# A change to a kernel

A Trainium2 kernel in raw Bass. Each change is traced through the code before it is run; then its result is given, and at the end why.

## The inputs

From the reference program:

~~~python
kernel_name = 'mk_audio_tower_d1_tok_audfeat4096_r4_b67b80'
~~~

The reference program's inputs, by name, type and shape:

~~~text
x: float32 [32, 256, 256]
L0_tok_W_proj: float32 [1024, 1024]
L0_tok_b_proj: float32 [1024]
L0_tok_ln_g: float32 [1024]
L0_tok_ln_b: float32 [1024]
L0_tok_W_wgen: float32 [1024, 40]
L0_tok_b_wgen: float32 [40]
L0_tok_W_ff: float32 [1024, 1024]
L0_tok_b_ff: float32 [1024]
L0_attn_w_qkv: float32 [1536, 1024]
L0_attn_b_qkv: float32 [1536]
L0_attn_w_o: float32 [1024, 512]
L0_attn_b_o: float32 [1024]
L0_ffn_up: float32 [16, 64, 256]
L0_ffn_down: float32 [16, 256, 64]
L0_ffn_perm: int32 [1024]
~~~

## The kernel

This version passes the check below. Parts that the changes do not touch are left out, as marked.

~~~python
import concourse.bass as bass
from concourse import mybir
from contextlib import ExitStack
BATCH, FRAMES, CHANNELS, STRIDE = 32, 256, 256, 4
SEQ = FRAMES // STRIDE
D = CHANNELS * STRIDE
TOKENS = BATCH * SEQ
P = 128
KB = D // P
N = 512
CH = TOKENS // N
TILES = N // P
TAPS, CONV_HEADS = 5, 8
LOGITS = TAPS * CONV_HEADS
PART = 512
HEAD = 64
PAIRS = PART // P
# ... lines 18 to 21 left out
B_PROJ, LN_G, LN_B, B_FF, B_O, B_Q, B_K, B_V, B_GEN = 0, 8, 16, 24, 32, 40, 44, 48, 52
VECS = 53
UNITS = TILES * CONV_HEADS
ROW = P + TAPS - 1
BAND = SEQ * (ROW + 1) + SEQ
def audio_tower(nc, x_t, w_proj, w_ff, w_gen, w_qkv_t, w_o_t, up, down, vecs, perm, *outs):
# ... lines 28 to 34 left out
    band_s = nc.dram_tensor("band_s", [CH, UNITS * BAND], F32, kind="Internal").ap()
    ctx = ExitStack()
    with ctx:
        base = (nc.sbuf_base + 63) // 64 * 64
        def place(name, shape, dt, at):
            return nc.alloc_sbuf_tensor_at(name, shape, dt, offset=base + at)
        def sem(name):
            return ctx.enter_context(nc.semaphore(name))
        KIB = 1024
        R1, R2, CONST = 0, 64 * KIB, 128 * KIB
        STAGE = CONST + 7 * KIB
        LNT = STAGE + 8 * KIB
        E = LNT + 10 * KIB
        ident = place("ident", [P, P], F32, CONST)
        fold = place("fold", [P, LOGITS], F32, CONST + 1792)
        mean_w = place("mean_w", [P, P], F32, CONST + 512)
# ... lines 51 to 65 left out
        stage = place("stage", [P, 4, N], F32, STAGE)
        wg_raw = place("wg_raw", [P, KB, LOGITS], F32, LNT + 6 * KIB)
        wgs = place("wgs", [P, KB, LOGITS], F32, LNT + 8 * KIB)
        c_bc = place("c_bc", [P, LOGITS], F32, CONST + 6688)
        ccol = place("ccol", [P, 1], F32, CONST + 6848)
        diagc = place("diagc", [P, LOGITS], F32, CONST + 6880)
        acc = place("acc", [P, N], F32, LNT)
# ... lines 73 to 78 stand in the diff
        xa_l = place("xa_l", [P, KB, N], F32R, E + 16 * KIB)
        xs = place("xs", [P, KB, N], F32, R2)
        ho = place("ho", [P, KB, N], F32, R2 + 16 * KIB)
        zero = place("zero", [P, UNITS * BAND // P], F32, R2 + 48 * KIB)
        mean_t = place("mean_t", [P, N], F32, E + 52 * KIB)
        db0 = place("db0", [P, KB, N], F32, R2 + 32 * KIB)
# ... lines 85 to 87 left out
        db_late = place("db_late", [P, KB, N], F32, R1)
# ... lines 89 to 93 left out
        ar = place("ar", [P, 2, N // 2], F32, E + 8 * KIB)
# ... lines 95 to 101 left out
        fo = [place(f"fo{i}", [P, N], F32, at)
              for i, at in enumerate((E + 50 * KIB, E + 52 * KIB, LNT + 2 * KIB, LNT + 4 * KIB))]
        sq0 = place("sq0", [P, 2, N], F32, E + 32 * KIB)
        dc = place("dc", [P, KB, N], F32, R1 + 16 * KIB)
# ... lines 106 to 115 stand in the diff
        pr = place("pr", [P, 2, N // 2], F32, E + 40 * KIB)
        pt = place("pt", [P, 2, N // 2], F32, E + 44 * KIB)
# ... lines 118 to 123 stand in the diff
        vs0 = place("vs0", [P, PAIRS, N], F32, LNT)
        h2 = [place(f"h2_{i}", [P, KB, N], F32, E + 32 * i * KIB) for i in range(2)]
        up_f = place("up_f", [P, KB, FF_MID], F32, R1)
        dn_f = place("dn_f", [P, KB * FFB, FF_IN], F32, R1 + 32 * KIB)
        gt = [place(f"gt{i}", [P, FFB, N], F32, at) for i, at in enumerate((R2, R1 + 40 * KIB))]
# ... lines 129 to 131 left out
        dd = place("dd", [P, KB, N], F32, R2 + 48 * KIB)
        mtd = [place(f"mtd{i}", [P, N], F32, at) for i, at in enumerate((E + 48 * KIB, R2 + 8 * KIB))]
        rtd = [place(f"rtd{i}", [P, N], F32, at) for i, at in enumerate((E + 50 * KIB, R2 + 10 * KIB))]
        bank = [ctx.enter_context(nc.psum_tensor(f"bank{i}", [P, N], F32)) for i in range(8)]
# ... lines 136 to 154 stand in the diff
        sm5, exp5, skewed = (sem(s) for s in ("sm5", "exp5", "skewed"))
        band_ld = [[sem(f"band_ld{n}{i}") for i in range(2)] for n in range(2)]
        yt_mm, at_mm, yt_ev, ar_ev = (
            sem(s) for s in ("yt_mm", "at_mm", "yt_ev", "ar_ev"))
        cv_mm, cv_hi, cv_lo, ff_mm, ff_ev, ff_add = (
            sem(s) for s in ("cv_mm", "cv_hi", "cv_lo", "ff_mm", "ff_ev", "ff_add"))
        res_ld = [sem(f"res_ld{i}") for i in range(2)]
        fo_st = [sem(f"fo_st{i}") for i in range(4)]
        c_ld, xc_sc, xc_hi, xc_lo, xc_used = (sem(s) for s in ("c_ld", "xc_sc", "xc_hi", "xc_lo", "xc_used"))
        v_mm, v_ev, qk_mm, q_ev, k_ev = (
            sem(s) for s in ("v_mm", "v_ev", "qk_mm", "q_ev", "k_ev"))
        s_mm, s_masked, s_max, s_sub, s_exp, s_sum, s_rec, s_norm = (
            sem(s) for s in ("s_mm", "s_masked", "s_max", "s_sub", "s_exp", "s_sum", "s_rec", "s_norm"))
        pt_mm, pt_ev, pv_mm, vo_ev, vo_st = (
            sem(s) for s in ("pt_mm", "pt_ev", "pv_mm", "vo_ev", "vo_st"))
        vs_ld, vs_hi, vs_lo, vs_used, o_mm, o_ev = (
            sem(s) for s in ("vs_ld", "vs_hi", "vs_lo", "vs_used", "o_mm", "o_ev"))
        o_ld = [[sem(f"o_ld{i}{g}") for g in range(2)] for i in range(2)]
# ... lines 173 to 193 left out
        def weight_units():
            units = []
            for half in range(2):
                for k in range(KB):
                    cols = slice(half * N, half * N + N)
                    units.append((w_proj[k * P:(k + 1) * P, cols], wp_h[:, k, cols], wp_l[:, k, cols], "v"))
            for half in range(2):
                for k in range(KB):
# ... lines 202 to 216 stand in the diff
        lo_before = [[sum(1 for u in units[:n] if u[3] == who) for n in range(len(units) + 1)] for who in "vg"]
        def one_seq(x, s):
            return x.rearrange("p (t s q) -> p s t q", s=2, q=SEQ)[:, s]
        def cv_out(n, h, s):
            return bank[cv_banks(n, h)[s]][:, 0:N // 2].rearrange("p (t q) -> p t q", q=SEQ)
        def wait_units(e, upto):
            if lo_before[0][upto]:
# ... lines 224 to 246 stand in the diff
        def split3(pe, o, w_hl, x_hl, start, stop):
            (wh, wl), (xh, xl) = w_hl, x_hl
# ... lines 249 to 251 left out
        def ln_sum_pool(g, L, blk):
            g.tensor_tensor(acc[:, :], blk(0), blk(1), ALU.add).then_inc(ln_sum, 1)
            for k in range(2, KB):
                since(g, ln_sum, L, 7, k - 1)
                g.tensor_tensor(acc[:, :], acc[:, :], blk(k), ALU.add).then_inc(ln_sum, 1)
        def ln_mean_pe(pe, L):
            since(pe, ln_sum, L, 7, 7)
            since(pe, ln_std, L - 1, 1, 1)
            pe.matmul(bank[LN_BANK][:, :], mean_w[:, :], acc[:, :], start=True, stop=True).then_inc(ln_mean, 1)
        def ln_center_dve(v, L, k, src, dst):
            if k == 0:
                since(v, ln_mean, L, 1, 1)
            v.tensor_tensor(dst, src, bank[LN_BANK][:, :], ALU.subtract).then_inc(ln_d, 1)
        def ln_square_act(act, L, k, d):
            since(act, ln_d, L, 8, k + 1)
            if k >= 2:
                since(act, ln_vac, L, 7, max(1, k - 2))
            act.activation(squares(L)[:, k % 2, :], d, ACT.Square).then_inc(ln_sq, 1)
        def squares(L):
            return sq0 if isinstance(L, int) and L in (CH - 1, CH) else sq
        def ln_var_add(g, L, k):
            since(g, ln_sq, L, 8, k + 1)
            if k > 1:
                since(g, ln_vac, L, 7, k - 1)
            t, at = (sq8, k) if L >= 3 * CH - 2 else (squares(L), k % 2)
            g.tensor_tensor(vacc[:, :], t[:, 0, :] if k == 1 else vacc[:, :], t[:, at, :],
                            ALU.add).then_inc(ln_vac, 1)
        def ln_var_pool(g, L):
            for k in range(1, KB):
                ln_var_add(g, L, k)
# ... lines 282 to 293 left out
        def stat_sum_pool(g, L, k, blk):
            if k > 1:
                since(g, ln_sum, L, 7, k - 1)
            g.tensor_tensor(acc[:, :], blk(0) if k == 1 else acc[:, :], blk(k), ALU.add).then_inc(ln_sum, 1)
        def stat_copy_act(act, L, S):
# ... lines 299 to 301 left out
            act.activation(mean_t[:, :], bank[LN_BANK][:, :], ACT.Copy).then_inc(st_copied, 1)
        def stat_center(e, L, S, k, src):
# ... lines 304 to 307 left out
            elif L < 3 * CH - 2 and k >= 2:
                since(e, ln_vac, L, 7, max(1, k - 2))
            dst = sq8[:, k, :] if L >= 3 * CH - 2 else sq[:, k % 2, :]
            e.tensor_tensor(dst, src, mean_t[:, :], ALU.subtract).then_inc(ln_d, 1)
        def stat_square_act(act, L, k):
# ... lines 313 to 321 stand in the diff
            for t in range(TILES):
                if L < CH:
                    tokens = vacc[:, t * P:(t + 1) * P]
                else:
                    tokens = vacc[:, :].rearrange("q (p t) -> q t p", t=TILES)[:, t, :]
                mm = pe.matmul(bank[b][:, t:t + 1], tokens, mean_w[:, 0:1],
                               start=True, stop=True)
            mm.then_inc(ln_var, 1)
        def stat_std_act(act, L, b=LN_BANK):
# ... lines 331 to 334 left out
            act.activation(rstd4[:, :], bank[b][:, 0:TILES], ACT.Sqrt, bias=eps[:, 0:1]).then_inc(ln_std, 1)
# ... lines 336 to 340 left out
        def _(sp):
# ... lines 342 to 346 left out
                    sp.dma_start(rows[:, :], perm).then_inc(const_ld, 16)
            for k in range(KB):
# ... lines 349 to 355 stand in the diff
            def a_load(c):
                for k in range(KB):
                    sp.wait_ge(a_lo, (c - 1) * KB + k + 1)
                    sp.dma_start(xs[:, k, :], x_t[k * P:(k + 1) * P, c * N:(c + 1) * N]).then_inc(a_ld[k], 16)
            def stat_store(S, i):
                if i == 0:
                    sp.wait_ge(st_copied, S + 1)
                    sp.dma_start(stat_s[S, 0:1, :], mean_t[0:1, :]).then_inc(mean_st, 16)
                else:
                    sp.wait_ge(ln_rstd, S + 1 if S < CH - 1 else S + CH + 2)
                    if S < CH - 1:
                        sp.dma_start(stat_s[S, 1].rearrange("(t p) -> p t", p=P), rstd4[:, :],
                                     allow_slow_non_contiguous=True).then_inc(rstd_st, 16)
                    else:
                        sp.dma_start(stat_s[S, 1].rearrange("(p t) -> p t", t=TILES), rstd4[:, :]).then_inc(rstd_st, 16)
            def a_store(c, g):
                sp.wait_ge(a_ev, c * KB + 4 * g + 4)
                sp.dma_start(h0_s[c, :, g * 4 * N:(g + 1) * 4 * N],
                             ho[:, 4 * g:4 * g + 4, :]).then_inc(a_st[g], 16)
# ... lines 375 to 381 stand in the diff
                sp.dma_start(db[n][:, :, :], h0_s[n]).then_inc(b_ld[n], 16)
                if n < CH - 1:
                    sp.wait_ge(mean_st, 16 * (n + 1))
                    sp.wait_ge(rstd_st, 16 * (n + 1))
                    if n > 0:
                        sp.wait_ge(y_scaled, KB * n)
                    sp.dma_start(mt[:, :], stat_s[n, 0].partition_broadcast(P)).then_inc(b_ld[n], 16)
# ... lines 389 to 395 stand in the diff
                    sp.dma_start(dst, wk5[s * SEQ:(s + 1) * SEQ, :, :]).then_inc(skewed, 16)
# ... lines 397 to 404 stand in the diff
                    sp.wait_ge(at_mm, n * KB)
                src = band_s[n].rearrange("(u n) -> u n", u=UNITS)[:, TAPS - 1:TAPS - 1 + SEQ * ROW]
                src = src.rearrange("(m a) (q n) -> a q m n", a=2, q=SEQ)[:, :, :, 0:P]
                dst = band0 if n == 0 else band
                for i in range(2):
                    part = slice(i * UNITS // 4, (i + 1) * UNITS // 4)
                    for a in range(2):
                        sp.dma_start(dst[a * SEQ:(a + 1) * SEQ, part, :], src[a][:, part, :])\
                          .then_inc(band_ld[n % 2][i], 16)
            for c in range(CH):
                if c + 1 < CH:
                    a_load(c + 1)
# ... lines 417 to 435 stand in the diff
                if 8 * c + m >= 2:
                    sp.wait_ge(ff_add, 8 * c + m - 1)
# ... lines 438 to 449 left out
            for c in range(CH):
                if c == 1:
                    b_load(2)
                    band_load(2)
                if c == 2:
                    band_skew(3)
# ... lines 456 to 475 stand in the diff
                elif c == 1:
                    sp.wait_ge(qk_mm, 8 * CH)
# ... lines 478 to 481 left out
            def h2_load(c):
                if c == 0:
                    sp.wait_ge(qk_mm, 8 * CH)
                elif c == 1:
                    sp.wait_ge(pv_mm, PAIRS * CH)
                else:
                    sp.wait_ge(ln_d, 8 * (2 * CH + c - 1))
# ... lines 489 to 494 left out
                sp.wait_ge(vo_ev, 8 * c + 2 * m + 2)
                sp.dma_start(vals_s[c, :, m * N:(m + 1) * N], vo[:, :]).then_inc(vo_st, 16)
# ... lines 497 to 503 stand in the diff
                        c_load(c + 2)
# ... lines 505 to 511 stand in the diff
            h2_load(1)
            for i in range(4):
# ... lines 514 to 519 left out
            def d_stat_load(n):
                sp.wait_ge(mean_st, 16 * (CH + n))
                sp.wait_ge(rstd_st, 16 * (CH + n))
# ... lines 523 to 552 left out
        def _(g):
# ... lines 554 to 572 left out
            g.memset(zero[:, :], 0.0).then_inc(zero_ok, 1)
            def a_sum(c, ks):
                for k in ks:
                    since(g, a_ev, c, 8, k + 1)
                    stat_sum_pool(g, c, k, lambda i: ho[:, i, :])
            g.wait_ge(masks_ok, 15)
# ... lines 579 to 584 stand in the diff
            def b_add(c, m):
                since(g, ff_ev, c, 8, m + 1)
                since(g, res_ld[m % 2], c, 64, 16 * (m // 2 + 1))
                g.tensor_tensor(fo[m % 4][:, :], fo[m % 4][:, :], res[:, m % 2, :], ALU.add).then_inc(ff_add, 1)
            def c_sum(n):
                since(g, c_ld, n, 16, 16)
# ... lines 591 to 598 stand in the diff
            for m in range(6):
                b_add(CH - 2, m)
            c_sum(0)
            for m in range(6, KB):
                b_add(CH - 2, m)
# ... lines 604 to 664 left out
        def _(act):
# ... lines 666 to 707 left out
            def y_base(n, k):
                since(act, y_scaled, n, 8, k + 1)
                act.activation(db[n][:, k, :], db[n][:, k, :], ACT.Identity,
                               bias=vec[:, LN_B + k:LN_B + k + 1]).then_inc(y_b, 1)
# ... lines 712 to 748 left out
            for u in range(U_FF, U_FF + 4):
                unit_hi(act, u)
            for h in range(CONV_HEADS + 1):
                if h < CONV_HEADS:
# ... lines 753 to 764 stand in the diff
                    last = lambda e: None
# ... lines 766 to 768 left out
            def xc_high(n, k):
                since(act, xc_sc, n, 8, k + 1)
                released(act, n - 1, k, KB, xc_used, qk_mm)
                act.activation(xc_h[:, k, :], dc[:, k, :], ACT.Copy).then_inc(xc_hi, 1)
# ... lines 773 to 778 stand in the diff
                    act.wait_ge(mean_st, 16 * (CH - 1))
# ... lines 780 to 788 left out
                if not ahead:
                    c_squares(0)
# ... lines 791 to 804 stand in the diff
                    c_std(0)
                    for k in range(KB):
# ... lines 807 to 812 stand in the diff
                    if h == CONV_HEADS:
# ... lines 814 to 819 stand in the diff
            b_step(CH - 1, False)
# ... lines 821 to 829 left out
            def c_pt(c, m, b=PT_BANK):
                since(act, pt_mm, c, PAIRS, m + 1)
                since(act, pv_mm, c, PAIRS, m)
                act.activation(pt[:, :, :], bank[b][:, :].rearrange("p (j n) -> p j n", j=2), ACT.Copy).then_inc(pt_ev, 1)
            def c_vals(c, m, banks=PV_BANK):
                since(act, pv_mm, c, PAIRS, m + 1)
                since(act, vo_st, c, 64, 16 * m)
                for s in range(2):
# ... lines 838 to 844 stand in the diff
                    since(act, v_mm, c, 4, t + 1)
                    since(act, pv_mm, c - 1, PAIRS, PAIRS)
                    act.activation(vv[:, t, :], bank[t][:, :], ACT.Copy).then_inc(v_ev, 1)
            def vs_high(c, ks):
                for k in ks:
                    since(act, vs_ld, c, 16, 16)
                    released(act, c - 1, k, PAIRS, vs_used, o_mm)
# ... lines 852 to 863 stand in the diff
                if ahead and later:
                    c_squares(c + 1)
# ... lines 866 to 872 stand in the diff
                        unit_hi(act, u)
                    vs_high(0, range(PAIRS))
                if ahead:
# ... lines 876 to 930 left out
        def _(v):
# ... lines 932 to 1023 left out
                        a_low(c + 1, k)
            y_prep(0)
# ... lines 1026 to 1032 stand in the diff
                    ins = v.tensor_tensor(one_seq(cv_l[:, h, :], s), cv_out(n, h, s),
                                          one_seq(cv_h[:, h, :].bitcast(F32), s), ALU.subtract)
                ins.then_inc(cv_lo, 1)
            for h in range(CONV_HEADS + 1):
                if h < CONV_HEADS:
# ... lines 1038 to 1056 stand in the diff
                    for k in range(KB):
                        v.tensor_tensor(db_late[:, k, :], db_late[:, k, :], rstd[:, :], ALU.mult).then_inc(xh_sc, 1)
                        if k > 0:
                            y_low(CH - 1, k - 1, db_late)
                    y_low(CH - 1, KB - 1, db_late)
# ... lines 1062 to 1078 left out
            def xc_low(n, k):
                since(v, xc_hi, n, 8, k + 1)
                since(v, xc_sc, n, 8, k + 1)
                v.tensor_tensor(xc_l[:, k, :], dc[:, k, :], xc_h[:, k, :].bitcast(F32),
                                ALU.subtract).then_inc(xc_lo, 1)
# ... lines 1084 to 1125 left out
            def o_low(c, ks):
                for k in ks:
                    since(v, vs_hi, c, 4, k + 1)
                    src = vs0 if c == 0 else vs
                    v.tensor_tensor(vs_l[:, k, :], src[:, k, :], vs_h[:, k, :].bitcast(F32),
                                    ALU.subtract).then_inc(vs_lo, 1)
            def c_step(c, ahead):
                later = not (isinstance(c, int) and c == 0)
# ... lines 1134 to 1143 left out
                else:
                    o_low(0, range(PAIRS))
                c_qk(c, 2)
# ... lines 1147 to 1155 stand in the diff
                    c_qk(c + 1, 0)
            chunks(v, 0, CH - 1, lambda c: c_step(c, True))
            c_step(CH - 1, False)
            def o_evac(c, ms):
                for m in ms:
                    v.wait_ge(o_ld[c % 2][m // 4], 16 * (c // 2 + 1))
                    v.wait_ge(o_mm, 8 * c + m + 1)
                    v.scalar_tensor_tensor(out=h2[c % 2][:, m, :], in0=bank[m][:, :],
                                           scalar=vec[:, B_O + m:B_O + m + 1], in1=h2[c % 2][:, m, :],
                                           op0=ALU.add, op1=ALU.add).then_inc(o_ev, 1)
            def o_sum(c):
                for m in range(SUM_SPLIT, KB):
                    v.wait_ge(o_ev, 8 * c + m + 1)
                    v.wait_ge(ln_sum, 7 * (2 * CH + c) + m - 1)
                    v.tensor_tensor(acc[:, :], acc[:, :], h2[c % 2][:, m, :], ALU.add).then_inc(ln_sum, 1)
# ... lines 1171 to 1222 left out
        def _(pe):
            def a_group(c, g, k):
# ... lines 1225 to 1234 left out
                for m in ms:
                    cols = slice(m * P, (m + 1) * P)
                    mm = split3(pe, bank[m][:, :], (wp_h[:, k, cols], wp_l[:, k, cols]),
# ... lines 1238 to 1242 left out
            def gate_weights():
# ... lines 1244 to 1247 left out
                for k in range(KB):
                    mm = pe.matmul(bank[7][0:LOGITS, 64:65], wg_raw[:, k, :], vec[:, LN_B + k:LN_B + k + 1],
# ... lines 1250 to 1276 left out
            def gate_block(n, k):
                since(pe, yr_lo, n, 8, k + 1)
                if k == 0 and n < CH - 1:
                    pe.wait_ge(a_ev, 8 * (n + 1))
                if k == 0 and n == CH - 1:
                    pe.wait_ge(ff_ev, 8)
                for whole in (True, False) if k == 0 else (False, True):
                    if whole:
                        mm = pe.matmul(bank[7][0:2 * LOGITS, :], wg[:, k, :, :], yr_h[:, k % 2, :],
                                       start=k == 0, stop=k == KB - 1)
                    else:
                        mm = pe.matmul(bank[7][0:LOGITS, :], wg[:, k, 0, :], yr_l[:, k % 2, :],
                                       start=False, stop=False)
                mm.then_inc(yr_used, 1)
            def gate_turn(n):
                since(pe, lg_ev, n, 1, 1)
                for t in range(TILES):
                    mm = pe.matmul(bank[7][:, t * LOGITS:(t + 1) * LOGITS],
# ... lines 1295 to 1305 stand in the diff
                    pe.wait_ge(yt_ev, 8 * n + h - 1)
                y, b = db[n], band0 if n == 0 else band
                for t in range(TILES):
                    mm = pe.transpose(bank[YT_BANKS[h % 2]][:, t * P:(t + 1) * P], y[:, h, t * P:(t + 1) * P],
                                      ident[:, :])
# ... lines 1311 to 1326 stand in the diff
                else:
                    pe.wait_ge(cv_lo, 8 * n + h)
                since(pe, yt_ev, n, 8, h + 1)
                since(pe, ar_ev, n, 8, h + 1)
                halves = [slice(SEQ * i, SEQ * i + SEQ) for i in range(2)]
                for t in range(TILES):
                    for f in range(2):
                        col = t * P + f * SEQ
                        for s in range(2):
                            mm = pe.matmul(bank[cv_banks(n, h)[s]][halves[f], t * SEQ:(t + 1) * SEQ],
                                           yt[halves[s], h % 2, col:col + SEQ],
                                           ar[halves[s], h % 2, t * SEQ:(t + 1) * SEQ], start=True, stop=True)
                mm.then_inc(cv_mm, 1)
            def ff_group(c, g, k):
# ... lines 1341 to 1343 left out
                if isinstance(c, int) and c == 0 and g < 2:
                    wait_units(pe, U_FF + KB * g + k + 1)
                for m in ms:
                    cols = slice(m * P, (m + 1) * P)
                    mm = split3(pe, bank[m][:, :], (wf_h[:, k, cols], wf_l[:, k, cols]),
# ... lines 1349 to 1359 stand in the diff
                    if not ahead and i == 1:
                        pe.wait_ge(ff_ev, 8 * (CH - 1))
                        ln_mean_pe(pe, CH)
                    if not ahead and i == 9:
                        ln_var_pe(pe, CH)
                    ff_group(c, i // KB, i % KB)
                    if c == 1 and 0 <= i - 5 < KB:
                        gate_block(LATE, i - 5)
                    if c == 1 and i == 14:
# ... lines 1369 to 1377 stand in the diff
                    pe.wait_ge(ff_ev, 8 * c)
                else:
# ... lines 1380 to 1388 left out
            turn(0, 0)
            for h in range(CONV_HEADS):
# ... lines 1391 to 1402 stand in the diff
                else:
                    since(pe, q_ev, c, 4, 1)
                    since(pe, k_ev, c, 4, 1)
                for k in range(KB):
                    since(pe, xc_lo, c, 8, k + 1)
                    if isinstance(c, int) and c == 0:
                        wait_units(pe, U_V + k + 1)
                    if beside and k == 4:
                        beside()
                    for t in ts:
                        cols = slice(t * P, (t + 1) * P)
                        mm = split3(pe, bank[t][:, :], (xc_h[:, k, cols], xc_l[:, k, cols]),
                                    (wv_h[:, k, :], wv_l[:, k, :]), k == 0, k == KB - 1)
                        if k == KB - 1:
# ... lines 1417 to 1422 stand in the diff
                    since(pe, q_ev, c - 1, 4, 4)
                    since(pe, k_ev, c - 1, 4, 4)
                cols = slice(m * P, (m + 1) * P)
                for k in range(KB):
                    if m == 0:
                        since(pe, xc_lo, c, 8, k + 1)
                        if first:
                            wait_units(pe, U_QK + 2 * k + 2)
                    for i, (wh, wl) in enumerate(((wq_h, wq_l), (wk_h, wk_l))):
                        mm = split3(pe, bank[i][:, :], (wh[:, k, cols], wl[:, k, cols]),
                                    (xc_h[:, k, :], xc_l[:, k, :]), k == 0, k == KB - 1)
                        if k == KB - 1:
                            mm.then_inc(qk_mm, 1)
                    if m == PAIRS - 1 and k < KB - 1:
                        mm.then_inc(xc_used, 1)
                    if beside and k == 3:
                        beside()
            def c_scores(c, m):
# ... lines 1441 to 1444 left out
                for u in range(TILES // 2):
                    for s in range(2):
                        for i in range(2):
                            at = (2 * u + i) * P + s * SEQ
                            for j in range(2):
                                mm = pe.matmul(bank[4 + j][halves[i], u * P + s * SEQ:u * P + (s + 1) * SEQ],
# ... lines 1451 to 1454 left out
            def c_turn(c, m, b=PT_BANK):
                for j in range(2):
# ... lines 1457 to 1461 left out
                    for u in range(TILES // 2):
                        at = j * N // 2 + u * P
                        mm = pe.transpose(bank[b][:, at:at + P], pr[:, j, u * P:(u + 1) * P], ident[:, :])
                mm.then_inc(pt_mm, 1)
            def c_mix(c, m, banks=PV_BANK):
# ... lines 1467 to 1470 left out
                for t in range(TILES):
                    for j in range(2):
                        col = m * P + j * HEAD
                        for s in range(2):
                            mm = pe.matmul(bank[banks[s]][halves[j], t * SEQ:(t + 1) * SEQ],
# ... lines 1476 to 1478 left out
            def c_step(c, ahead):
                later = not (isinstance(c, int) and c == 0)
# ... lines 1481 to 1547 left out
            def ff_up(c, a, blk):
# ... lines 1549 to 1551 left out
                cols = slice(blk * P, (blk + 1) * P)
                halves = [slice(FF_IN * j, FF_IN * (j + 1)) for j in range(2)]
                for j, r in enumerate(halves):
                    mm = pe.matmul(bank[2 * blk + j][:, :], up_f[r, a, cols], dd[r, a, :], start=True, stop=True)
# ... lines 1556 to 1570 left out
            for s in range(CH * KB):
# ... lines 1572 to 1578 left out
                    if s == VAR_AT[i]:
                        stat_var_pe(pe, 3 * CH - 2 + i, 2 * CH - 3 + i, FF_VAR_BANK)
# ... lines 1581 to 1587 stand in the diff
VAR_BANK = 3
# ... lines 1589 to 1594 stand in the diff
def kernel(**inputs):
    import numpy as np
# ... lines 1597 to 1599 left out
    def cols(v):
# ... lines 1601 to 1617 left out
    for name, v in arrays.items():
        v = np.ascontiguousarray(v)
        given[name] = v
        args.append(nc.dram_tensor(name, v.shape, mybir.dt.from_np(v.dtype), kind="ExternalInput").ap())
    for c in range(CH):
        args.append(nc.dram_tensor(f"out_{c}", (D, N), mybir.dt.float32, kind="ExternalOutput").ap())
# ... lines 1624 to 1627 left out
~~~

## The check

Each version is built for the chip and then run in the instruction-level simulator with its race detector on. The run must end, and the outputs must be finite and agree with the reference within bounds. A version can fail by a data race, a semaphore race, a deadlock, NaN or inf, wrong values, a read of memory that it has not written, or a refusal by the build. The simulator fills memory that was never written with NaN and refuses most reads of bytes that still belong to an earlier tile. The race detector takes semaphore waits and drains, with what follows from them, as order. Queue order serves between TensorE's matmuls and transposes, except in the row-tile case below; on another engine it does not order a compute instruction's write after an earlier compute instruction's read, whatever the distance. It also counts as data races, when nothing orders them, two engines on one PSUM bank and 32-partition quadrant, reads included; two matmuls from different row tiles of one tiling mode into one bank and quadrant; and two Pool instructions in which different Q7 cores both read or both write the same 16 partitions, the cores being counted from each operand's start partition. A wait on an engine's compute instruction covers its earlier compute instructions. Most reads of SBUF or PSUM bytes last written under another tensor's name are refused, padding included.

## Change 1, to the kernel above

~~~diff
--- before.py
+++ after.py
@@ -73,6 +73,7 @@
         sq = place("sq", [P, 2, N], F32, LNT + 2 * KIB)
         vacc = place("vacc", [P, N], F32, LNT + 6 * KIB)
         rstd = place("rstd", [P, N], F32, LNT + 8 * KIB)
+        mean3 = place("mean3", [P, N], F32, LNT + 8 * KIB)
         wp_h = place("wp_h", [P, KB, D], F32R, R1)
         wp_l = place("wp_l", [P, KB, D], F32R, R1 + 32 * KIB)
         xa_h = place("xa_h", [P, KB, N], F32R, E)
@@ -106,10 +107,13 @@
         vv = place("vv", [P, TILES, PART], F32, R1)
         wk_h = place("wk_h", [P, KB, PART], F32R, R1 + 32 * KIB)
         wk_l = place("wk_l", [P, KB, PART], F32R, R1 + 48 * KIB)
-        wv_h = place("wv_h", [P, KB, PART], F32R, R2)
-        wv_l = place("wv_l", [P, KB, PART], F32R, R2 + 16 * KIB)
-        wq_h = place("wq_h", [P, KB, PART], F32R, R2 + 32 * KIB)
-        wq_l = place("wq_l", [P, KB, PART], F32R, R2 + 48 * KIB)
+        wk_r = place("wk_r", [P, KB, PART], F32, R1 + 48 * KIB)
+        wv_l = place("wv_l", [P, KB, PART], F32R, R2)
+        wv_r = place("wv_r", [P, KB, PART], F32, R2)
+        wv_h = place("wv_h", [P, KB, PART], F32R, R2 + 16 * KIB)
+        wq_l = place("wq_l", [P, KB, PART], F32R, R2 + 32 * KIB)
+        wq_r = place("wq_r", [P, KB, PART], F32, R2 + 32 * KIB)
+        wq_h = place("wq_h", [P, KB, PART], F32R, R2 + 48 * KIB)
         xc_h = place("xc_h", [P, KB, N], F32R, E)
         xc_l = place("xc_l", [P, KB, N], F32R, E + 16 * KIB)
         qk = place("qk", [P, 2, N], F32, E + 32 * KIB)
@@ -118,6 +122,7 @@
         vo = place("vo", [P, N], F32, E + 52 * KIB)
         wo_h = place("wo_h", [P, PAIRS, D], F32R, R2)
         wo_l = place("wo_l", [P, PAIRS, D], F32R, R2 + 16 * KIB)
+        wo_r = place("wo_r", [P, PAIRS, D], F32, R2 + 16 * KIB)
         vs_h = place("vs_h", [P, PAIRS, N], F32R, R1 + 16 * KIB)
         vs_l = place("vs_l", [P, PAIRS, N], F32R, R1 + 24 * KIB)
         vs = place("vs", [P, PAIRS, N], F32, E + 16 * KIB)
@@ -136,19 +141,20 @@
         LN_BANK = 6
         const_ld = sem("const_ld")
         masks_ok = sem("masks_ok")
-        stage_ld = [sem(f"stage_ld{i}") for i in range(4)]
+        w_ld = [sem(f"w_ld{i}") for i in range(RAW)]
+        ff_used = sem("ff_used")
         w_hi = sem("w_hi")
         w_lo_v = sem("w_lo_v")
         w_lo_g = sem("w_lo_g")
         wg_ok = sem("wg_ok")
         wg_mm, wg_cent, wg_hi, wg_lo = sem("wg_mm"), sem("wg_cent"), sem("wg_hi"), sem("wg_lo")
-        zero_ok, band_zeroed = sem("zero_ok"), [sem(f"band_zeroed{c}") for c in range(CH)]
+        zero_ok, band_zeroed = sem("zero_ok"), sem("band_zeroed")
         a_ld = [sem(f"a_ld{k}") for k in range(KB)]
         a_hi, a_lo, a_used, a_mm, a_ev = (sem(s) for s in ("a_hi", "a_lo", "a_used", "a_mm", "a_ev"))
         a_st = [sem(f"a_st{g}") for g in range(2)]
         ln_sum, ln_vac, ln_mean, ln_d, ln_sq, ln_var, ln_std, ln_rstd = (
             sem(s) for s in ("ln_sum", "ln_vac", "ln_mean", "ln_d", "ln_sq", "ln_var", "ln_std", "ln_rstd"))
-        st_copied, mean_st, rstd_st = sem("st_copied"), sem("mean_st"), sem("rstd_st")
+        st_copied, mean_st, rstd_st, mean3_ok = sem("st_copied"), sem("mean_st"), sem("rstd_st"), sem("mean3_ok")
         b_ld, y_cent = [sem(f"b_ld{n}") for n in range(CH)], sem("y_cent")
         xh_sc, y_scaled, y_b, yr_hi, yr_lo, yr_used, lg_ev, lgt_mm = (
             sem(s) for s in ("xh_sc", "y_scaled", "y_b", "yr_hi", "yr_lo", "yr_used", "lg_ev", "lgt_mm"))
@@ -202,15 +208,18 @@
                     cols = slice(half * N, half * N + N)
                     units.append((w_ff[k * P:(k + 1) * P, cols], wf_h[:, k, cols], wf_l[:, k, cols], "g"))
             for k in range(KB):
-                units.append((w_qkv_t[k * P:(k + 1) * P, 2 * PART:3 * PART], wv_h[:, k, :], wv_l[:, k, :], "v"))
+                units.append((w_qkv_t[k * P:(k + 1) * P, 2 * PART:3 * PART], wv_h[:, k, :], wv_l[:, k, :], "v",
+                              wv_r[:, k, :], k // 2 + 1))
             for k in range(KB):
-                for col, h, l, who in ((0, wq_h, wq_l, "g" if k < 4 else "v"), (1, wk_h, wk_l, "v")):
+                for col, h, l, who, r, dead in ((0, wq_h, wq_l, "g" if k < 4 else "v", wq_r, k // 2 + 1),
+                                                (1, wk_h, wk_l, "v", wk_r, k + 1)):
                     units.append((w_qkv_t[k * P:(k + 1) * P, col * PART:(col + 1) * PART],
-                                  h[:, k, :], l[:, k, :], who))
+                                  h[:, k, :], l[:, k, :], who, r[:, k, :], dead))
             for half in range(2):
                 for k in range(PAIRS):
                     cols = slice(half * N, half * N + N)
-                    units.append((w_o_t[k * P:(k + 1) * P, cols], wo_h[:, k, cols], wo_l[:, k, cols], "g"))
+                    units.append((w_o_t[k * P:(k + 1) * P, cols], wo_h[:, k, cols], wo_l[:, k, cols], "g",
+                                  wo_r[:, k, cols], None))
             return units
         units = weight_units()
         U_PROJ, U_FF, U_V, U_QK, U_O, U_END = 0, 16, 32, 40, 56, 64
@@ -224,23 +233,42 @@
                 e.wait_ge(w_lo_v, lo_before[0][upto])
             if lo_before[1][upto]:
                 e.wait_ge(w_lo_g, lo_before[1][upto])
+        def raw_load(e, u):
+            src, _, _, _, raw, dead = units[u]
+            if dead is None:
+                e.wait_ge(v_mm, 4 * CH)
+            elif dead == KB:
+                e.wait_ge(ff_mm, 8 * CH)
+            else:
+                e.wait_ge(ff_used, dead)
+            if u - RAW >= U_V:
+                who = 0 if units[u - RAW][3] == "v" else 1
+                e.wait_ge((w_lo_v, w_lo_g)[who], lo_before[who][u - RAW + 1])
+            e.dma_start(raw, src).then_inc(w_ld[(u - U_V) % RAW], 16)
+        def unit_landed(e, u):
+            if u >= U_V:
+                i = (u - U_V) % RAW
+                e.wait_ge(w_ld[i], 16 * ((u - U_V) // RAW + 1 + (U_V // 4 if i < 4 else 0)))
+            else:
+                e.wait_ge(w_ld[u % 4], slot_count(u))
         def unit_load(e, u):
             if u >= 4:
                 who = 0 if units[u - 4][3] == "v" else 1
                 e.wait_ge((w_lo_v, w_lo_g)[who], lo_before[who][u - 3])
             src = units[u][0]
-            e.dma_start(stage[:, u % 4, :], src).then_inc(stage_ld[u % 4], 16)
+            e.dma_start(stage[:, u % 4, :], src).then_inc(w_ld[u % 4], 16)
         def slot_count(u):
             return 16 * (u // 4 + 1)
         def unit_views(u):
-            return stage[:, u % 4, :], units[u][1], units[u][2]
+            raw = units[u][4] if u >= U_V else stage[:, u % 4, :]
+            return raw, units[u][1], units[u][2]
         def unit_hi(act, u):
-            act.wait_ge(stage_ld[u % 4], slot_count(u))
+            unit_landed(act, u)
             st, h, _ = unit_views(u)
             act.activation(h, st, ACT.Copy).then_inc(w_hi, 1)
         def unit_lo(e, u):
             e.wait_ge(w_hi, u + 1)
-            e.wait_ge(stage_ld[u % 4], slot_count(u))
+            unit_landed(e, u)
             st, h, l = unit_views(u)
             e.tensor_tensor(l, st, h.bitcast(F32), ALU.subtract)\
              .then_inc(w_lo_v if units[u][3] == "v" else w_lo_g, 1)
@@ -313,9 +341,9 @@
             since(act, ln_d, L, 8, k + 1)
             d = sq8[:, k, :] if L >= 3 * CH - 2 else sq[:, k % 2, :]
             act.activation(d, d, ACT.Square).then_inc(ln_sq, 1)
-        def stat_mean_pe(pe, L):
+        def stat_mean_pe(pe, L, b=LN_BANK):
             since(pe, ln_sum, L, 7, 7)
-            pe.matmul(bank[LN_BANK][:, :], mean_w[:, :], acc[:, :], start=True, stop=True).then_inc(ln_mean, 1)
+            pe.matmul(bank[b][:, :], mean_w[:, :], acc[:, :], start=True, stop=True).then_inc(ln_mean, 1)
         def stat_var_pe(pe, L, S, b=LN_BANK):
             since(pe, ln_vac, L, 7, 7)
             since(pe, st_copied, S, 1, 1)
@@ -349,7 +377,7 @@
                 unit_load(sp, U_PROJ + KB + k)
             def band_zero(c):
                 sp.wait_ge(zero_ok, 1)
-                sp.dma_start(band_s[c].rearrange("(p n) -> p n", p=P), zero[:, :]).then_inc(band_zeroed[c], 16)
+                sp.dma_start(band_s[c].rearrange("(p n) -> p n", p=P), zero[:, :]).then_inc(band_zeroed, 16)
             band_zero(0)
             for u in range(U_FF, U_FF + 4):
                 unit_load(sp, u)
@@ -375,7 +403,7 @@
             def b_load(n):
                 for g in range(2):
                     sp.wait_ge(a_st[g], 16 * (n + 1))
-                if n in (1, 3):
+                if n == 1:
                     sp.wait_ge(a_mm, CH * KB)
                 elif n == 2:
                     sp.wait_ge(yt_mm, KB * n)
@@ -389,7 +417,7 @@
                     sp.dma_start(rt[:, :], stat_s[n, 1].partition_broadcast(P)).then_inc(b_ld[n], 16)
             def band_skew(n):
                 sp.wait_ge(sm5, n * 8 + 8)
-                sp.wait_ge(band_zeroed[n], 16)
+                sp.wait_ge(band_zeroed, 16 * min(n + 2, CH))
                 for s in range(2):
                     dst = band_s[n].rearrange("(u n) -> u n", u=UNITS)[:, s * SEQ:s * SEQ + SEQ * (ROW + 1)]
                     dst = dst.rearrange("u (q n) -> q u n", q=SEQ)[:, :, 0:TAPS]
@@ -397,8 +425,7 @@
             def band_load(n):
                 sp.wait_ge(skewed, 32 * (n + 1))
                 if n == 0:
-                    for c in range(CH):
-                        sp.wait_ge(band_zeroed[c], 16)
+                    sp.wait_ge(band_zeroed, 16 * CH)
                 elif n == 1:
                     sp.wait_ge(a_mm, CH * KB)
                 else:
@@ -417,19 +444,17 @@
                     band_zero(c + 1)
                 if c == CH - 1:
                     b_load(0)
+                    band_load(0)
                 if c > 0:
                     stat_store(c - 1, 0)
                     stat_store(c - 1, 1)
                     band_skew(c - 1)
-                if c == CH - 1:
-                    band_load(0)
                 a_store(c, 0)
                 a_store(c, 1)
             b_load(1)
             band_load(1)
             for u in range(U_FF + 4, U_FF + 12):
                 unit_load(sp, u)
-            b_load(3)
             for u in range(U_FF + 12, U_V):
                 unit_load(sp, u)
             def res_load(c, m):
@@ -456,20 +481,18 @@
                     band_load(3)
                 res_load(c, 0)
                 res_load(c, 1)
-                if c == CH - 1:
-                    for u in range(U_V, U_V + 4):
-                        unit_load(sp, u)
                 for m in range(KB):
+                    if c == CH - 1:
+                        for u in {4: range(U_V, U_QK), 6: range(U_QK, U_QK + 2), 7: range(U_QK + 2, U_QK + 4)}.get(m, ()):
+                            raw_load(sp, u)
                     ff_store(c, m)
                     if m == 5 and c == CH - 2:
                         c_load(0)
                     if m + 2 < KB:
                         res_load(c, m + 2)
-            for u in range(U_V + 4, U_QK + 8):
-                unit_load(sp, u)
+            for u in range(U_QK + 4, U_O):
+                raw_load(sp, u)
             c_load(1)
-            for u in range(U_QK + 8, U_O):
-                unit_load(sp, u)
             def vs_load(c):
                 if c == 0:
                     sp.wait_ge(xc_sc, 8 * CH)
@@ -497,7 +520,7 @@
             for c in range(CH):
                 if c + 1 == CH:
                     for u in range(U_O, U_O + 4):
-                        unit_load(sp, u)
+                        raw_load(sp, u)
                     vs_load(0)
                 for m in range(PAIRS):
                     if m == PAIRS - 1 and c + 2 < CH:
@@ -505,7 +528,7 @@
                     vo_store(c, m)
                     if c + 1 == CH and m == 0:
                         for u in range(U_O + 4, U_END):
-                            unit_load(sp, u)
+                            raw_load(sp, u)
                     if c + 1 == CH and m == 1:
                             h2_load(0)
             vs_load(1)
@@ -579,6 +602,7 @@
             for c in range(CH - 1):
                 a_sum(c, range(1, KB))
                 ln_var_pool(g, c)
+            a_sum(CH - 1, range(1, KB))
             g.wait_ge(at_mm, 8)
             for u in range(U_FF, U_V):
                 unit_lo(g, u)
@@ -591,8 +615,13 @@
                 ln_sum_pool(g, n + CH, lambda k: dc[:, k, :])
             for m in range(3):
                 b_add(0, m)
-            ln_var_pool(g, CH - 1)
-            for m in range(3, KB):
+            for k in range(1, 4):
+                ln_var_add(g, CH - 1, k)
+            for m in range(3, 6):
+                b_add(0, m)
+            for k in range(4, KB):
+                ln_var_add(g, CH - 1, k)
+            for m in range(6, KB):
                 b_add(0, m)
             for m in range(KB):
                 b_add(1, m)
@@ -753,12 +782,16 @@
                     turn_evac(0, h)
                 if h > 0:
                     conv_high(0, h - 1)
+                if h == MEAN_AFTER + 2:
+                    act.wait_ge(ln_mean, CH)
+                    act.activation(mean3[:, :], bank[MEAN_BANK][:, :], ACT.Copy).then_inc(mean3_ok, 1)
             for i in range(2):
                 act.wait_ge(a_st[i], 16 * CH)
             for u in range(U_FF + 4, U_FF + 8):
+                act.wait_ge(ln_d, 8 * (CH - 1) + u - U_FF - 3)
                 unit_hi(act, u)
-            def c_squares(n):
-                for k in range(KB):
+            def c_squares(n, ks=range(KB)):
+                for k in ks:
                     ln_square_act(act, n + CH, k, dc[:, k, :])
             def c_std(n):
                 if isinstance(n, int) and n == 0:
@@ -773,6 +806,7 @@
             def b_step(c, ahead):
                 first = c == 0
                 if first:
+                    act.wait_ge(ln_d, 8 * CH)
                     for k in range(KB):
                         y_base(1, k)
                         unit_hi(act, U_FF + 8 + k)
@@ -791,14 +825,11 @@
                 ff_relu(c, 0)
                 ff_relu(c, 1)
                 ff_relu(c, 2)
-                if first:
-                    for k in range(KB):
-                        ln_square_act(act, CH - 1, k, db_late[:, k, :])
                 if c == 1:
-                    for k in range(4):
-                        y_base(2, k)
+                    y_base(2, 0)
+                    y_base(2, 1)
                     gate_logits(CH - 1)
-                    for k in range(4, KB):
+                    for k in range(2, KB):
                         y_base(2, k)
                     gate_exp(CH - 1)
                 if not ahead:
@@ -807,6 +838,10 @@
                         xc_high(0, k)
                 for m in range(3, 6):
                     ff_relu(c, m)
+                if not ahead:
+                    for k in range(4):
+                        act.wait_ge(ff_used, 4 + k // 2 + 1)
+                        unit_hi(act, U_V + k)
                 for h in range(CONV_HEADS + 1):
                     if ahead and h < CONV_HEADS:
                         turn_evac(c + 1, h)
@@ -814,6 +849,8 @@
                         ff_relu(c, 6)
                     if ahead and h > 0:
                         conv_high(c + 1, h - 1)
+                    if first and h < CONV_HEADS:
+                        ln_square_act(act, CH - 1, h, db_late[:, LATE_ORDER[h], :])
                 ff_relu(c, 7)
             for c in range(CH - 1):
                 b_step(c, True)
@@ -838,7 +875,7 @@
                     act.activation(one_seq(vo[:, :], s),
                                    bank[banks[s]][:, 0:N // 2].rearrange("p (t q) -> p t q", q=SEQ), ACT.Identity,
                                    bias=vec[:, B_V + m:B_V + m + 1]).then_inc(vo_ev, 1)
-            for u in range(U_V, U_V + 16):
+            for u in range(U_V + 4, U_O):
                 unit_hi(act, u)
             def c_values(c, ts):
                 for t in ts:
@@ -852,12 +889,12 @@
                     src = vs0 if c == 0 else vs
                     act.activation(vs_h[:, k, :], src[:, k, :], ACT.Copy).then_inc(vs_hi, 1)
             c_values(0, range(TILES))
-            for u in range(U_V + 16, U_O):
-                unit_hi(act, u)
             c_qk(0, 0)
             def c_step(c, ahead):
                 later = not (isinstance(c, int) and c == 0)
                 c_softmax_exp(c, 0)
+                if ahead and not later:
+                    c_squares(c + 1, range(5))
                 if later:
                     c_vals(c - 1, PAIRS - 1)
                     c_values(c, range(TILES))
@@ -866,7 +903,7 @@
                 c_qk(c, 1)
                 c_pt(c, 0)
                 if ahead and not later:
-                    c_squares(c + 1)
+                    c_squares(c + 1, range(5, KB))
                 c_softmax_exp(c, 1)
                 if not ahead:
                     for u in range(U_O, U_O + 4):
@@ -1026,7 +1063,7 @@
             def band_evac(n, h):
                 since(v, at_mm, n, 8, h + 1)
                 since(v, cv_mm, n, 8, h - 1)
-                v.tensor_copy(ar[:, h % 2, :], bank[AT_BANKS[h % 2]][:, 0:N // 2]).then_inc(ar_ev, 1)
+                v.tensor_copy(ar[:, h % 2, :], bank[AT_BANK][:, 0:N // 2]).then_inc(ar_ev, 1)
             def conv_low(n, h):
                 for s in range(2):
                     v.wait_ge(cv_hi, 16 * n + 2 * h + s + 1)
@@ -1038,19 +1075,13 @@
                     band_evac(0, h)
                 if h > 0:
                     conv_low(0, h - 1)
-            def late_sum():
-                v.wait_ge(b_ld[CH - 1], 16)
-                for k in range(1, KB):
-                    if k > 1:
-                        v.wait_ge(ln_sum, 7 * (CH - 1) + k - 1)
-                    v.tensor_tensor(acc[:, :], db_late[:, 0, :] if k == 1 else acc[:, :], db_late[:, k, :],
-                                    ALU.add).then_inc(ln_sum, 1)
             def b_step(c):
                 if c == 0:
+                    v.wait_ge(mean3_ok, 1)
+                    v.wait_ge(a_mm, 8 * CH)
+                    for k in LATE_ORDER:
+                        v.tensor_tensor(db_late[:, k, :], ho[:, k, :], mean3[:, :], ALU.subtract).then_inc(ln_d, 1)
                     y_prep(1)
-                    late_sum()
-                    for k in range(KB):
-                        ln_center_dve(v, CH - 1, k, db_late[:, k, :], db_late[:, k, :])
                 if c == 1:
                     ln_rstd_dve(v, CH - 1)
                     v.wait_ge(ln_sq, 8 * CH)
@@ -1147,9 +1178,12 @@
                 c_softmax_in(c, 2)
                 c_softmax_out(c, 2)
                 if ahead:
-                    for k in range(KB):
+                    for k in range(LOW_FIRST):
                         xc_low(c + 1, k)
                 c_qk(c, 3)
+                if ahead:
+                    for k in range(LOW_FIRST, KB):
+                        xc_low(c + 1, k)
                 c_softmax_in(c, 3)
                 c_softmax_out(c, 3)
                 if ahead:
@@ -1295,11 +1329,10 @@
                                    lg[:, t * P:(t + 1) * P], fold[0:2 * LOGITS, :], start=True, stop=True)
                 mm.then_inc(lgt_mm, 1)
             def turn(n, h):
-                if h == 0:
-                    pe.wait_ge(y_b, 8 * n + 8)
+                pe.wait_ge(y_b, 8 * n + h + 1)
                 if h < 2:
                     if n == 0:
-                        pe.wait_ge(a_ev, 8 * CH)
+                        pe.wait_ge(a_ev, 8 * (CH - 1) + YT_BANKS[1] + 1)
                     else:
                         pe.wait_ge(ff_ev, 8 * (n - 1) + YT_BANKS[h] + 1)
                 else:
@@ -1311,16 +1344,17 @@
                 mm.then_inc(yt_mm, 1)
                 if h % 4 == 0:
                     pe.wait_ge(band_ld[n % 2][h // 4], 32 * (n // 2 + 1))
-                if h >= 2:
-                    pe.wait_ge(ar_ev, 8 * n + h - 1)
+                if h >= 1:
+                    pe.wait_ge(ar_ev, 8 * n + h)
                 elif n > 0:
-                    pe.wait_ge(ff_ev, 8 * (n - 1) + AT_BANKS[h] + 1)
+                    pe.wait_ge(ff_ev, 8 * (n - 1) + AT_BANK + 1)
                 for u in range(TILES // 2):
-                    mm = pe.transpose(bank[AT_BANKS[h % 2]][:, u * P:(u + 1) * P], b[:, h * TILES // 2 + u, :],
+                    mm = pe.transpose(bank[AT_BANK][:, u * P:(u + 1) * P], b[:, h * TILES // 2 + u, :],
                                       ident[:, :])
                 mm.then_inc(at_mm, 1)
             def conv(n, h):
                 if n == 0:
+                    pe.wait_ge(a_ev, 8 * (CH - 1) + cv_banks(n, h)[1] + 1 + (h == 0))
                     since(pe, cv_lo, n, 8, h - 1)
                 elif h == 0:
                     pe.wait_ge(ff_ev, 8 * (n - 1) + CV_BANKS[0][1] + 1)
@@ -1349,11 +1383,13 @@
                                 (cv_h[:, k, :], cv_l[:, k, :]), k == 0, k == KB - 1)
                     if k == KB - 1:
                         mm.then_inc(ff_mm, 1)
+                if g == 2 and c == CH - 1 and k < KB - 1:
+                    mm.then_inc(ff_used, 1)
             def b_step(c, ahead):
                 LATE = CH - 1
                 for i in range(2 * KB):
-                    if c == 0 and i == 12:
-                        ln_mean_pe(pe, LATE)
+                    if c == 0 and i == KB:
+                        pe.wait_ge(mean3_ok, 1)
                     if c == 1 and i == 1:
                         pe.wait_ge(ff_ev, 8)
                         ln_var_pe(pe, LATE)
@@ -1369,9 +1405,7 @@
                         gate_turn(LATE)
                 if ahead:
                     turn(c + 1, 0)
-                if c == 0:
-                    pe.wait_ge(ln_d, 8 * CH)
-                elif c == 1:
+                if c == 1:
                     pe.wait_ge(ln_std, CH)
                     pe.wait_ge(sm5, 8 * LATE + 1)
                 elif ahead:
@@ -1391,12 +1425,14 @@
                 if h + 1 < CONV_HEADS:
                     turn(0, h + 1)
                 conv(0, h)
+                if h == MEAN_AFTER:
+                    stat_mean_pe(pe, CH - 1, MEAN_BANK)
             for c in range(CH - 1):
                 b_step(c, True)
             b_step(CH - 1, False)
             def c_values(c, ts, beside=None):
-                if isinstance(c, int) and c == 0:
-                    pe.wait_ge(ff_ev, 8 * CH)
+                if c == 0:
+                    pe.wait_ge(ff_ev, 8 * (CH - 1) + TILES)
                 elif 2 in ts:
                     since(pe, pt_ev, c - 1, 4, 4)
                     since(pe, vo_ev, c - 1, 8, 8)
@@ -1417,6 +1453,8 @@
                             mm.then_inc(v_mm, 1)
             def c_qk(c, m, beside=None):
                 first = isinstance(c, int) and c == 0
+                if m == 0 and first:
+                    pe.wait_ge(ff_ev, 8 * CH)
                 if m == 1 or (m == 0 and first):
                     since(pe, v_ev, c, 4, 2)
                 elif m == 0:
@@ -1581,7 +1619,9 @@
                 if s == VAR_AT[0]:
                     stat_mean_pe(pe, 3 * CH - 1)
 A_GROUPS = [(0, 1, 2), (3, 4, 5), (6, 7)]
-YT_BANKS, AT_BANKS, CV_BANKS = (0, 2), (1, 5), ((3, 4), (6, 7))
+YT_BANKS, AT_BANK, CV_BANKS = (0, 2), 1, ((3, 4), (6, 7))
+MEAN_AFTER, MEAN_BANK = 3, 5
+LATE_ORDER = (0, 2, 4, 6, 1, 3, 5, 7)
 PT_BANK, PT_LAST = 2, 6
 PV_BANK, PV_LAST = (7, 3), (7, 0)
 SUM_SPLIT = 5
@@ -1589,6 +1629,8 @@
 CENTERS = ({0: (0, 1), 1: (2, 3), 2: (4, 5), 3: (6, 7)},
            {8: (0, 1), 9: (2, 3), 10: (4, 5), 11: (6, 7)})
 VAR_AT, FF_VAR_BANK = (6, 14), 7
+RAW = 9
+LOW_FIRST = 6
 PREP_AFTER, GATHER_AFTER = 4, 5
 def cv_banks(n, h):
     return CV_BANKS[h % 2 if n == 0 else 0]
~~~

### Trace

1. The hunks, in order.
 - `mean3` placed at LNT+8K, over `rstd`.
 - Raw tiles `wk_r`, `wv_r`, `wq_r`, `wo_r` placed over the low tiles; the high/low places of `wv` and `wq` swap.
 - `stage_ld` becomes nine `w_ld`; `ff_used` is new; `band_zeroed` goes from CH semaphores to one; `mean3_ok` is new.
 - `raw_load` and `unit_landed` added; units carry a raw view and a `dead` count.
 - `stat_mean_pe` takes a bank. `band_zero`, `band_skew` and `band_load` use the single semaphore; `band_load(0)` moves up; `b_load(3)` goes.
 - SP issues raw loads inside the last feed-forward chunk.
 - Pool sums chunk 3 from `ho` and splits its variance adds.
 - ACT copies `mean3`, gates `wf` units on `ln_d`, moves squares and splits `c_squares`.
 - DVE centres chunk 3 from `ho` in `LATE_ORDER`; `xc_low` is split.
 - PE uses one `AT_BANK`, finer `y_b`/`a_ev` waits, the mean in bank 5, `ff_used`, and later `ff_ev` waits.

2. Raw tiles. Do name and in-place use hold? `raw_load` writes `wv_r`; `unit_hi` reads it into `wv_h`, 16 KiB higher; `unit_lo` waits `w_hi` at u+1, reads `wv_r` and writes `wv_l` on the same bytes, and the matmul reads `wv_l`. Each reader uses the last writer's name. `wo_r` waits `v_mm` 16, after the last use of `wv`. Closed.

3. `w_ld` counts. Stage slots take units 0..31, eight each. For u=32, i=0: 16*(0+1+8)=144, the ninth load. For u=41: i=0, 16*(1+1+8)=160, and `raw_load(41)` first waits for the low part of unit 32. For u=36: i=4, 16. Each slot has one load in flight, so these counts are exact. Closed.

4. `ff_used`. It rises for g=2, c=3, k=0..6, to at most 7. Dead counts are at most 4 for `wv`/`wq`; for `wk`, k+1 up to 7, and 8 becomes `ff_mm` 32. ACT's early units wait 5, 5, 6, 6. Does SP stall at m=4? The stores m=0..3 are already issued and `res` is loaded to m=5, so ACT's `ff_relu` 3..5 can run, and PE's g=2 raises `ff_used`. At m=6, `raw_load(41)` wants the low part of unit 32, whose high part ACT now makes before `ff_relu(c, 6)`. DVE's position for that low part is in left-out lines; nothing printed shows a cycle.

5. `mean3` and `ho`. PE computes the mean into bank 5 after `conv(0, 3)`; `conv(0, 1)` already waited `a_ev` 24+7+1=32, so bank 5 is evacuated. ACT copies it at h=5 after `ln_mean` 4. PE re-enters bank 5 with g=1, after `mean3_ok`. DVE centres in the order 0,2,4,6,...; the `wf` unit U_FF+4 overwrites what would be `ho` block 0 if `wf_h` lies at R2, and waits `ln_d` 25; U_FF+5 waits 26 for block 2; units from +8 wait 32. The order agrees. `db_late` over `wp_h` waits `a_mm` 32. Closed.

6. Variance of chunk 3. ACT squares h=0..7; square 6 waits `ln_vac` for four adds, and Pool makes the fourth after `b_add` 3..5. Those need `ff_relu` 3..5, which stand before the h loop. No cycle.

7. `AT_BANK`. `turn(n, h)` for h≥1 waits `ar_ev` 8n+h, the evacuation of h-1, which needs `cv_mm` only to h-2. PE order is turn 0, turn 1, conv 0, turn 2, so each is reachable. For n=0, `a_ev` 24+3=27 covers banks 0..2, bank 1 included. Closed.

8. `band_zeroed`. `band_zero(c)` is `sp.dma_start(..., zero[:, :]).then_inc(band_zeroed, 16)`, gated only on `zero_ok` 1. What is in flight at each wait? `band_zero(0)` is issued before the loop. Iteration c issues `band_zero(c + 1)` under `if c + 1 < CH:`, ahead of `band_skew(c - 1)`. CH is 2048/512=4.
 - c=0: zeros 0 and 1 issued.
 - c=1: zero 2 issued, then `band_skew(0)` waits 16*min(2, 4)=32. Three transfers are out, total 48.
 - c=2: zero 3 issued, then `band_skew(1)` waits 48 of a possible 64.
 - c=3: `band_skew(2)` waits 64 of 64, exact; `band_load(0)` waits 64, exact.

9. Can the 32 at `band_skew(0)` be met without zero 0 complete? The Trainium skill's DMA page states that completion is not FIFO per issuing engine, that an increment of 16 is posted engine by engine, and that two DMAs in flight on one semaphore let a later one fill the count for an earlier one. Zeros 1 and 2 alone give 32, and mixed partial counts do too.

10. Does some other wait order zero 2 after zeros 0 and 1? Between them SP runs `a_load`, waiting on `a_lo`, and `a_store`, waiting on `a_ev`; both come from compute on other buffers. `zero` is only read, so no reuse wait exists. `sm5` precedes the skew and follows the logits. `band_zeroed` has no earlier waiter in the printed lines. So zero 2's increments are unordered with the wait for 32, and zero 3's with the wait for 48.

11. Consequence. The wait can be satisfied by different sets of increments, and `band_skew(0)` writes `band_s[0]`, the bytes zero 0 fills. Before the change each chunk had its own semaphore and a wait of exactly 16. A semaphore race is the first description; the DRAM write overlap is its result.

12. Remaining: `band_load(0)` waits `skewed` 32 with skews 0 and 1 issued. Skew 1 needs `sm5` 16; the reuse wait on `wk5` is in left-out lines. `xc_low` blocks 6 and 7 only move later and keep `xc_hi`. `c_values(0)` waits `ff_ev` 28 for banks 0..3, and `c_qk` waits 32.

13. Weighing. The raw-weight and mean paths close. The shared `band_zeroed`, with a threshold one transfer below what has been issued, stands on every schedule as an ambiguous wait, early in the run. The doubt is whether the detector takes transfers of one queue as finishing in order. The forecast is a semaphore race at `band_skew(0)`.

Verdict before the run: it fails with a semaphore race (chance of passing: 30 in 100).

### Result

The version passed the check. It also gave the right result on a Trainium2 chip.

## Why change 1 passed

A near version failed with a data race:

~~~text
RaceCondition: Single-core race (core 0)
WRITE(band0_87) without proper synchronization with prior op READ(zero_84) that updates band_zeroed to 64, but this WRITE only waited on band_zeroed >= 48. Both are SDMA packets (numbered per (queue, engine) ring, over the whole run, in the order their producers registered them): prior is packets on HWDGE queue of SP (qSPDynamicHW) engines 0,1,2,3,4,5,6,7,8,9,10,11,12,13,14,15 (#65 on engine 0); current is packets on HWDGE queue of SP (qSPDynamicHW) engines 0,1,2,3,4,5,6,7,8,9,10,11,12,13,14,15 (#75 on engine 0): the two DMAs spray these bytes over their engines differently (or the simulator d [cut]
[cut]
~~~

From that version to this one:

~~~diff
--- before.py
+++ after.py
@@ -425,7 +425,9 @@
             def band_load(n):
                 sp.wait_ge(skewed, 32 * (n + 1))
-                if n == 1:
+                if n == 0:
+                    sp.wait_ge(band_zeroed, 16 * CH)
+                elif n == 1:
                     sp.wait_ge(a_mm, CH * KB)
-                elif n > 1:
+                else:
                     sp.wait_ge(at_mm, n * KB)
                 src = band_s[n].rearrange("(u n) -> u n", u=UNITS)[:, TAPS - 1:TAPS - 1 + SEQ * ROW]
~~~

The riskiest place is `band_load(0)`. It is issued earlier than before, and `dst = band0 if n == 0 else band` writes bytes that the near version's message shows are shared with `zero`. Four `band_zero` DMAs read `zero`, so all four must be complete first.

The new `sp.wait_ge(band_zeroed, 16 * CH)` is 64, the whole total of 4 x 16, so no subset of increments can meet it. The near version lacks that branch. At c=3, `band_load(0)` precedes `band_skew(2)`, so the last wait on the semaphore is that of `band_skew(1)`, 16 * min(3, 4) = 48. The message names this pair: a write of `band0` against the read of `zero` that brings `band_zeroed` to 64. Before the change, the loop over `band_zeroed[c]` gave this protection.

The skews are sound by the Trainium skill's DMA page: an increment lands only after every earlier write from that SDMA engine, across its queues. `a_load(1)` is issued after `band_zero(0)`; before `band_skew(0)`, `a_load(2)` waits `a_lo` for chunk 1, computed from that load. The 128-partition shapes give 16 engines each, so zero 0 has landed. `band_skew(1)` follows likewise from `a_load(2)`, and `band_skew(2)` waits for 64.

The trace in hindsight. Step 10 went wrong, and steps 11 and 13 rest on it. It dismissed "`a_load`, waiting on `a_lo`, and `a_store`, waiting on `a_ev`" because they concern other buffers. The printed `sp.wait_ge(a_lo, (c - 1) * KB + k + 1)` shows that the preceding chunk's load had landed, and that load was issued after the zeroing in question; with the strongly ordered increment of the skill page, the zeroing had landed too. Its closing remark holds as far as it goes: zero 2's increments are unordered with the wait for 32, and zero 3's with the wait for 48, but the bytes that each skew writes had already been zeroed.

Step 9's arithmetic, that zeros 1 and 2 alone could give 32, describes a state these waits exclude. The detector's message also numbers increments cumulatively, "updates band_zeroed to 64", and the run raised no objection to the 32 and 48 thresholds.

Step 8 counted `band_load(0)` at 64 of 64 correctly, but never asked what that wait guards in SBUF: the reads of `zero` under `band0`. Step 10's "`zero` is only read, so no reuse wait exists" overlooks the same wait. The passing version does not have the fault forecast.

To carry over. When per-transfer DMA semaphores are merged into one, check each threshold against the increments issued so far, and before calling a lower one ambiguous, look for a later DMA of the same queue, on the same 16 engines, whose full completion was already waited for. Ask too whether the wait guards the DMA's source bytes as well as its destination.
